# A change to a kernel

A Trainium2 kernel in raw Bass. Each change is traced through the code before it is run; then its result is given, and at the end why.

## The inputs

From the reference program:

~~~python
kernel_name = 'mk_gnn_resnorm_d4_gnn_r32_0c809e'
~~~

The reference program's inputs, by name, type and shape:

~~~text
x: float32 [50000, 128]
src: int32 [25000]
dst: int32 [25000]
edge_attr_3: float32 [25000, 3]
edge_attr_64: float32 [25000, 64]
edge_weight: float32 [25000]
L0_gnn_W: float32 [128, 128]
L0_gnn_b: float32 [128]
L0_gnn_gamma: float32 [128]
L0_gnn_beta: float32 [128]
L1_gnn_W_up0: float32 [32, 32]
L1_gnn_W_up1: float32 [32, 32]
L1_gnn_mlp_w0: float32 [8, 64]
L1_gnn_mlp_b0: float32 [64]
L1_gnn_mlp_w1: float32 [64, 64]
L1_gnn_mlp_b1: float32 [64]
L1_gnn_mlp_w2: float32 [64, 128]
L1_gnn_mlp_b2: float32 [128]
L1_gnn_W_out0: float32 [64, 32]
L1_gnn_W_out1: float32 [64, 32]
L2_gnn_W_l: float32 [128, 128]
L2_gnn_b_l: float32 [128]
L2_gnn_W_r: float32 [128, 128]
L2_gnn_gamma: float32 [128]
L2_gnn_beta: float32 [128]
L3_gnn_W1: float32 [320, 128]
L3_gnn_b1: float32 [128]
L3_gnn_ln_g: float32 [128]
L3_gnn_ln_b: float32 [128]
L3_gnn_W2: float32 [128, 128]
L3_gnn_b2: float32 [128]
L3_gnn_gate_w: float32 [64, 1]
L3_gnn_gate_b: float32 [1]
L3_gnn_W_ih: float32 [384, 128]
L3_gnn_b_ih: float32 [384]
L3_gnn_W_hh: float32 [384, 128]
L3_gnn_b_hh: float32 [384]
~~~

## The kernel

This version passes the check below. Parts that the changes do not touch are left out, as marked.

~~~python
from contextlib import ExitStack
import concourse.bass as bass
from concourse import mybir
F32 = mybir.dt.float32
I32 = mybir.dt.int32
U32 = mybir.dt.uint32
ALU = mybir.AluOpType
# ... lines 8 to 13 stand in the diff
N_NODES = 50000
N_EDGES = 25000
NODE_GROUPS = -(-N_NODES // (GP * U)) * U
EDGE_GROUPS = -(-N_EDGES // GP)
NODES_PAD = NODE_GROUPS * GP
EDGES_PAD = EDGE_GROUPS * GP
PER_PART = EDGES_PAD // P
# ... lines 21 to 23 left out
HALF_TILES = EDGES_PAD // P // 2
MUL = 32
# ... lines 26 to 29 left out
SIGMA = 1.0 / (NB - 1)
LN_EPS = 1e-5
# ... lines 32 to 38 stand in the diff
        self.sem, self.base = sem, base
    def __call__(self, n):
        return self.sem, self.base + n
def build(nc, A, O):
    with ExitStack() as ctx:
        def sb(name, shape, dt=F32):
            return ctx.enter_context(nc.sbuf_tensor(name, shape, dt))
        pool_of_sems = {}
        def signal(name, total):
            sem, base = pool_of_sems.get(name) or (ctx.enter_context(nc.semaphore(name)), 0)
            pool_of_sems[name] = (sem, base + total)
            return Signal(sem, base)
        def uses(groups, u):
            return (groups + U - 1 - u) // U
        def signals(names, total):
            made = {}
            for n in names.split():
                n, _, times = n.partition("*")
                name, _, sem = n.partition("=")
# ... lines 58 to 76 stand in the diff
        for name in ("b0", "gamma0", "beta0", "bl", "gamma2", "beta2", "ln_g3", "ln_b3"):
# ... lines 78 to 103 left out
        m1 = sb("m1", [H1, H1])
        m2 = sb("m2", [H1 + 1, D])
# ... lines 106 to 113 left out
        NT = EDGE_GROUPS * G
# ... lines 115 to 125 left out
        ones_row = sb("ones_row", [1, GP])
        dst_own, dst_prev = (sb(n, [P, PER_PART], I32) for n in ("dst_own", "dst_prev"))
        same, goes_on, run_counts, run_gates, gate_part, logits, ones_part, zeros_part = (
# ... lines 129 to 132 left out
        ends_row = sb("ends_row", [1, 3, P])
# ... lines 134 to 139 stand in the diff
        bD = pair("bD", [P, G, D])
        bE = pair("bE", [P, G, D])
        bF = pair("bF", [P, G, D])
# ... lines 143 to 148 stand in the diff
        ratio = pair("ratio", [P, G])
        root = pair("root", [P, G])
        bA2 = pair("bA2", [P, G, D])
        bE2 = pair("bE2", [P, G, D])
        xt = pair("xt", [P, G, D])
        xt3 = pair("xt3", [P, G, D])
        gr = pair("gr", [P, G, D])
        gn = pair("gn", [P, G, D])
        vr = pair("vr", [P, G, 3, MUL])
        rh = pair("rh", [P, G, 3])
# ... lines 159 to 166 left out
        mid = pair("mid", [P, G, 2 * D])
        sums = [pair(f"sums{h}_", [P, G, D]) for h in range(2)]
# ... lines 169 to 171 left out
        vv = [pair(f"vv{n}_", [P, 2, G]) for n in range(NORMS)]
        rstd = [pair(f"rstd{n}_", [P, 2, G]) for n in range(NORMS)]
# ... lines 174 to 179 stand in the diff
        dst_col = pair("dst_col", [P, G])
# ... lines 181 to 183 left out
        e_row = pair("e_row", [NB, GP])
# ... lines 185 to 190 stand in the diff
            (w0, "w0"), (b0_col, "b0_col"), (wup, "wup"), (wl, "wl"), (wr, "wr"), (w1c, "w1c"), (w2, "w2"), (b2row, "b2row"),
            (wih, "wih"), (whh, "whh"), (bih, "bih"), (bhh, "bhh"), (m0, "m0"), (m1, "m1"), (m2, "m2"),
# ... lines 193 to 197 left out
        def flat(t):
            return t[:, :, :].rearrange("p j d -> p (j d)")
# ... lines 200 to 203 left out
        def tiles_of(g):
            return bass.ds(g * G, G)
        def tile_edges(j):
            return slice(j * P, (j + 1) * P)
        def reuse(eng, sem, g, each=1, stand=False):
            if isinstance(g, int) and g < U:
                return
            if stand:
                apart(eng, *sem(each * (g - (U - 1))))
            else:
                eng.wait_ge(*sem(each * (g - (U - 1))))
        def pipeline(eng, step, groups, last_lag, first_lag=0):
            def turn_of(turn, steps=range(U)):
                for v in steps:
                    def at(lag, stage):
                        g, u = turn * U + (v - lag), (v - lag) % U
                        if isinstance(g, int) and not 0 <= g < groups:
                            return
                        stage(g, u, turn + (v - lag - u) // U)
                    step(at)
            peeled = 1 - (-last_lag // U)
            for turn in range(first_lag // U, peeled):
                turn_of(turn)
            ends = groups // U + first_lag // U
            with eng.Fori(peeled, ends) as turn:
                turn_of(turn)
            for turn in range(ends, -(-(groups + last_lag) // U)):
                turn_of(turn)
        def reuse_dma(eng, sem, u, use, each=16, stand=False):
            if isinstance(use, int) and use == 0:
                return
            if stand:
                apart(eng, *sem[u](each * use))
            else:
                eng.wait_ge(*sem[u](each * use))
        su = signals("go loaded consts ident scaled e_stats e_mv e_add e_rstd e_norm e_gamma empty sq ssum root "
                                       "root_eps rinv rhat", 0)
        T_ATTR = " ".join(f"t_attr_in{c}=r_in{c}*{16 * uses(CHUNKS, c)}" for c in range(U)) + " "
# ... lines 242 to 248 stand in the diff
        nd = signals("y0 st1 mv1 var1 rs1 v_rstd ratio x1 x2 tr xt f_mm gelu rows_mm fg_mm sq2 mv2 var2 rs2 xb y st3 mv3 var3 rs3 x3 "
# ... lines 250 to 262 stand in the diff
        def apart(eng, sem, value):
            value = value if isinstance(value, int) else eng.to_reg(value)
            eng.wait_ge(*su["go"](1))
            eng.wait_ge(sem, value)
        def all_of(eng, by_buffer, groups, each=16):
            for u in range(U):
                eng.wait_ge(*by_buffer[u](each * uses(groups, u)))
# ... lines 270 to 285 stand in the diff
            for t, source in CONST_TILES:
                sp.dma_start(t[:, :], source).then_inc(su["loaded"].sem, 16)
            sp.dma_start(rhat[:, :, :].rearrange("p t c -> p (t c)"), A["edge_vec"]).then_inc(su["loaded"].sem, 16)
            by_part = lambda line: line.rearrange("o (p t) -> (o p) t", p=P)
# ... lines 290 to 295 stand in the diff
                sp.dma_start(attr_rows[c % U][:, :, :], A["attr"].rearrange("(p t) k -> p t k", p=P)
                             [:, c * PER_CHUNK:(c + 1) * PER_CHUNK, :]).then_inc(su[f"t_attr_in{c % U}"].sem, 16)
# ... lines 298 to 301 left out
            sp.dma_start(by_part(count_line), run_counts[:, :]).then_inc(su["t_stored"].sem, 16)
            sp.wait_ge(*su["t_stored"](48))
# ... lines 304 to 309 stand in the diff
                sp.dma_start(flat(bA[u]), node_rows(x0_table, g)).then_inc(ndd["x_in"][u].sem, 16)
            def node_store(ready, table_, buf, done):
                def stage(g, u, use):
                    sp.wait_ge(*ready(g + 1))
                    sp.dma_start(node_rows(table_, g), flat(buf[u])).then_inc(done[u].sem, 16)
                return stage
            def node_step(at):
# ... lines 317 to 323 stand in the diff
            def idx_load(k):
                def stage(g, u, use):
# ... lines 326 to 345 stand in the diff
                sp.dma_start(r_row[u][:, :], A["edge_r"][:, edges_of(g)].broadcast_to((NB, GP))).then_inc(pad["r_in"][u].sem, 16)
            def radial_store(g, u, use):
                sp.wait_ge(*pa["w_copied"](g + 1))
                sp.dma_start(radial_w[g], flat(bB[u])).then_inc(pad["w_st"][u].sem, 16)
            def s0_step(at):
                at(-1, idx_load(0))
# ... lines 352 to 358 stand in the diff
                reuse(sp, s1["m2"], g)
                sp.dma_start(flat(bB[u]), radial_w[g]).then_inc(s1d["w_in"][u].sem, 16)
# ... lines 361 to 383 stand in the diff
                sp.dma_start(attr[u][:, :], A["attr_t"][:, edges_of(g)]).then_inc(s3d["attr_in"][u].sem, 16)
# ... lines 385 to 393 left out
        def _(pool):
# ... lines 395 to 397 left out
            pool.memset(ident[:, :], 0.0).then_inc(su["ident"].sem, 1)
            pool.wait_ge(*su["ident"](1))
            pool.affine_select(out=ident[:, :], in_=ident[:, :], compare_op=ALU.not_equal, fill=1.0, base=0,
# ... lines 401 to 406 stand in the diff
            pool.wait_ge(*su["ssum"](1))
# ... lines 408 to 425 left out
                                   ALU.mult, ALU.add).then_inc(nd["var1"].sem, 1)
                pool.wait_ge(*nd["var1"](g + 1))
                pool.tensor_tensor(rstd[0][u][:, :, :], vv[0][u][:, :, :],
                                   neg_half[:, :].rearrange("p (a b) -> p a b", a=2), ALU.pow).then_inc(nd["rs1"].sem, 1)
# ... lines 430 to 442 left out
            def gather(table_, buf, col, done, u, tiles=range(G)):
                for j in tiles:
                    pool.indirect_dma_start(
                        out=buf[u][:, j, :], out_offset=None, in_=table_,
                        in_offset=bass.IndirectOffsetOnAxis(ap=idx[u][:, col + j:col + j + 1].bitcast(U32), axis=0),
# ... lines 448 to 456 stand in the diff
                    if tiles[0] == 0:
# ... lines 458 to 471 stand in the diff
                at(0, gather_src(0, x0_table, seg[0]["agg"]))
# ... lines 473 to 493 stand in the diff
                at(0, gather_src(3, x3_table, s3["trs"]))
# ... lines 495 to 501 stand in the diff
        def _(act):
# ... lines 503 to 518 left out
                act.activation(flat(ps[u][2]), flat(ps[u][2]), ACT.Tanh, bias=brz[:, 1:2], scale=0.5).then_inc(nd["z_tanh"].sem, 1)
# ... lines 520 to 522 left out
                act.copy(flat(xt[u]), flat(ps[u][0])).then_inc(nd["xt"].sem, 1)
# ... lines 524 to 529 left out
            def node_x2(g, u, use):
                act.wait_ge(*nd["ratio"](g + 1))
                act.wait_ge(*nd["x1"](g + 1))
                reuse_dma(act, ndd["x2_st"], u, use)
# ... lines 534 to 549 stand in the diff
            def square_of(source, target, ready, done, free):
# ... lines 551 to 558 left out
                act.activation(flat(gel[u]), flat(ps[u][0]), ACT.Gelu, bias=bl_col[:, 0:1]).then_inc(nd["gelu"].sem, 1)
# ... lines 560 to 566 left out
                act.copy(flat(xt3[u]), flat(ps[u][1])).then_inc(nd["xt3"].sem, 1)
# ... lines 568 to 580 left out
            def radial_square(g, u, use):
                act.wait_ge(*pa["clipped"](g + 1))
                reuse(act, pa["exped"], g)
                act.activation(sq_row[u][:, :], e_row[u][:, :], ACT.Square, bias=neg_centers[:, 0:1],
                               scale=1.0 / SIGMA).then_inc(pa["squared"].sem, 1)
# ... lines 586 to 598 left out
            def radial_copy(g, u, use):
                act.wait_ge(*pa["w_mm"](g + 1))
                reuse_dma(act, pad["w_st"], u, use)
                act.copy(flat(bB[u]), flat(ps[u][3])).then_inc(pa["w_copied"].sem, 1)
            def s0_step(at):
# ... lines 604 to 610 stand in the diff
            pipeline(act, s0_step, EDGE_GROUPS, 2)
            slots_done(act, 0)
            def copy_out(source, target, ready, done, free):
                def stage(g, u, use):
                    act.wait_ge(*ready(g + 1))
                    reuse(act, free, g)
# ... lines 617 to 623 stand in the diff
            def s2_gelu(g, u, use):
                act.wait_ge(*s2["f"](g + 1))
                act.activation(flat(ps[u][2]), flat(ps[u][2]), ACT.Gelu).then_inc(s2["gelu"].sem, 1)
# ... lines 627 to 633 stand in the diff
            def s3_relu(g, u, use):
# ... lines 635 to 644 left out
                act.activation(flat(ps[u][2]), flat(ps[u][2]), ACT.Tanh, bias=brz[:, 1:2], scale=0.5).then_inc(s3["z_tanh"].sem, 1)
            def s3_n(g, u, use):
                act.wait_ge(*s3["ni"](g + 1))
                reuse(act, s3["yb"], g)
# ... lines 649 to 655 stand in the diff
                at(1, copy_out(0, xt, s3["trs"], s3["xt"], s3["h_mm"]))
                at(1, copy_out(1, xt3, s3["tr"], s3["xt3"], s3["ya"]))
# ... lines 658 to 661 left out
        def _(pe):
# ... lines 663 to 665 left out
            def transposes(target, source):
                for j in range(G):
                    last = pe.transpose(target[:, j, :], source[:, j, :], ident[:, :])
                return last
# ... lines 670 to 679 left out
            pe.wait_ge(*su["t_into"](2))
# ... lines 681 to 691 stand in the diff
                pe.wait_ge(*nd["yb"](g + 1))
# ... lines 693 to 696 left out
                last.then_inc(nd["tr4"].sem, 1)
# ... lines 698 to 704 left out
                pe.matmul(flat(ps[u][2]), whh[:, D:2 * D], flat(xt3[u]), start=True, stop=True).then_inc(nd["z_mm"].sem, 1)
# ... lines 706 to 708 left out
                transposes(ps[u][0], bD[u]).then_inc(nd["tr"].sem, 1)
            def node_f(g, u, use):
                pe.wait_ge(*nd["xt"](g + 1))
                pe.matmul(flat(ps[u][0]), wr[:, :], flat(xt[u]), start=True, stop=True).then_inc(nd["f_mm"].sem, 1)
# ... lines 713 to 715 left out
                rows_by(ps[u][1], gel[u], center[:, :]).then_inc(nd["rows_mm"].sem, 1)
                rows_by(ps[u][0], gel[u], center_gamma2[:, :]).then_inc(nd["fg_mm"].sem, 1)
# ... lines 718 to 745 left out
                    last.then_inc(seg[k]["agg"].sem, 1)
# ... lines 747 to 768 left out
                rows_and_bias(ps[u][1], sums[0][u], w0_center[:, :], b0_center[0:1, :]).then_inc(s0["h_mm"].sem, 1)
# ... lines 770 to 775 left out
            pipeline(pe, s0_step, EDGE_GROUPS, 1)
            slots_done(pe, 0)
# ... lines 778 to 784 stand in the diff
                rows_by(ps[u][1], xt[u], wup[:, :]).then_inc(s1["up"].sem, 1)
# ... lines 786 to 790 left out
                last.then_inc(s1["h_mm"].sem, 1)
# ... lines 792 to 801 left out
                transposes(ps[u][0], bC[u]).then_inc(s2["tr"].sem, 1)
# ... lines 803 to 824 left out
                transposes(ps[u][1], bC[u]).then_inc(s3["tr"].sem, 1)
# ... lines 826 to 834 left out
                last.then_inc(s3["h_mm"].sem, 1)
# ... lines 836 to 848 left out
                pe.matmul(flat(ps[u][2]), whh[:, D:2 * D], x, start=False, stop=True).then_inc(s3["z_mm"].sem, 1)
# ... lines 850 to 853 left out
                transposes(ps[u][3], bE2[u]).then_inc(s3["tr4"].sem, 1)
# ... lines 855 to 865 left out
        def _(dve):
            dve.wait_ge(*su["loaded"](16 * CONST_LOADS))
            done = [0]
            def scaled(ins):
                done[0] += 1
                ins.then_inc(su["scaled"].sem, 1)
# ... lines 872 to 885 left out
            scaled(dve.memset(ones_row[:, :], 1.0))
            scaled(dve.tensor_scalar(m0[:, :], m0[:, :], NB ** 0.5, None, ALU.mult))
# ... lines 888 to 893 stand in the diff
            scaled(dve.memset(sums[1][1][:, :, :], 0.0))
            for u in range(U):
# ... lines 896 to 951 left out
            dve.scalar_tensor_tensor(run_counts[:, :], goes_on[:, :], into[:, 0:1], run_counts[:, :], ALU.mult, ALU.add).then_inc(su["t_count"].sem, 1)
            dve.wait_ge(*su["t_count"](1))
# ... lines 954 to 959 stand in the diff
            dve.reciprocal(norm[:, :], norm[:, :]).then_inc(su["rinv"].sem, 1)
# ... lines 961 to 963 left out
            dve.wait_ge(*su["t_tiles_mm"](1))
            for n, by_column in enumerate((gates, count_inv)):
# ... lines 966 to 971 stand in the diff
                    for j in range(G):
# ... lines 973 to 992 left out
            def normalize(n, u, target, source):
                for j in range(G):
                    last = dve.tensor_scalar(target[:, j, :], source[:, j, :], mv[n][u][:, j, 0:1], rstd[n][u][:, 0, j:j + 1],
                                             ALU.subtract, ALU.mult)
                return last
# ... lines 998 to 1009 left out
            def node_x1(g, u, use):
                dve.wait_ge(*nd["rs1"](g + 1))
# ... lines 1012 to 1018 stand in the diff
                dve.wait_ge(*nd["rs2"](g + 1))
                dve.wait_ge(*nd["fg_mm"](g + 1))
# ... lines 1021 to 1025 left out
                dve.scalar_tensor_tensor(flat(ps[u][3]), flat(gr[u]), 1.0, flat(ps[u][3]), ALU.add, ALU.mult).then_inc(nd["rh"].sem, 1)
# ... lines 1027 to 1030 left out
                dve.scalar_tensor_tensor(flat(bG[u]), flat(ps[u][2]), 3.0, flat(xt3[u]), ALU.add, ALU.mult).then_inc(nd["ya"].sem, 1)
# ... lines 1032 to 1035 left out
                normalize(2, u, bF[u], bA2[u]).then_inc(nd["x3"].sem, 1)
# ... lines 1037 to 1039 left out
                dve.scalar_tensor_tensor(flat(bE2[u]), flat(ps[u][2]), -1.0, flat(gn[u]), ALU.add, ALU.mult).then_inc(nd["yb"].sem, 1)
# ... lines 1041 to 1055 left out
            def select(k, gated=False):
# ... lines 1057 to 1065 stand in the diff
                        dve.tensor_copy(gate_t[u][:, :], gates[:, tiles_of(g)]).then_inc(s3["gcol"].sem, 1)
                    dve.wait_ge(*s["dcol"](g + 1))
# ... lines 1068 to 1074 left out
                    last.then_inc(s["S"].sem, 1)
# ... lines 1076 to 1080 left out
                    last.then_inc(s["mask"].sem, 1)
                return stage
            def rows_to_write(k):
                def stage(g, u, use):
# ... lines 1085 to 1090 stand in the diff
            def carry(k, banks, used):
# ... lines 1092 to 1103 left out
                                                     ALU.mult, ALU.add).then_inc(s["sums"].sem, 1)
# ... lines 1105 to 1148 left out
                                             ALU.mult, ALU.mult).then_inc(s["shift"].sem, 1)
# ... lines 1150 to 1170 left out
                dve.tensor_copy(rh[u][:, :, :], rhat[:, tiles_of(g), :]).then_inc(s1["rh"].sem, 1)
# ... lines 1172 to 1177 left out
                                  ALU.mult).then_inc(s1["m0b"].sem, 1)
                dve.wait_ge(*s1["rh"](g + 1))
                dve.tensor_tensor(vr[u][:, :, :, :], by_four(up, MUL, 3), unit, ALU.mult).then_inc(s1["vr"].sem, 1)
                dve.wait_ge(*s1["m0b"](g + 1))
                dve.tensor_tensor(by_four(md, 2 * MUL, 3), by_four(md, MUL, 1).broadcast_to((P, G, 3, MUL)), unit,
                                  ALU.mult).then_inc(s1["m1"].sem, 1)
                dve.wait_ge(*s1["vr"](g + 1))
                dve.tensor_tensor(rq[u][:, :, :], vr[u][:, :, 0, :], vr[u][:, :, 1, :], ALU.add).then_inc(s1["vr01"].sem, 1)
# ... lines 1186 to 1188 left out
                dve.tensor_tensor(rq[u][:, :, :], rq[u][:, :, :], vr[u][:, :, 2, :], ALU.add).then_inc(s1["vr012"].sem, 1)
                dve.wait_ge(*s1["vr012"](g + 1))
                dve.wait_ge(*s1["m1"](g + 1))
                dve.tensor_tensor(md[:, :, MUL:2 * MUL], wv[:, :, 3 * MUL:4 * MUL], rq[u][:, :, :], ALU.mult).then_inc(s1["m2"].sem, 1)
            def s1_y(g, u, use):
                dve.wait_ge(*s1["h_mm"](g + 1))
# ... lines 1195 to 1208 stand in the diff
            def s2_xb(g, u, use):
                dve.wait_ge(*s2d["x_in"][u](16 * (use + 1)))
# ... lines 1211 to 1221 left out
            def s2_step(at):
# ... lines 1223 to 1227 left out
                at(2, scaled_by(rows["gamma2"], 2, s2))
# ... lines 1229 to 1235 stand in the diff
                dve.wait_ge(*s3["rs1"](g + 1))
# ... lines 1237 to 1242 left out
                dve.scalar_tensor_tensor(flat(bG[u]), flat(gr[u]), 1.0, flat(ps[u][0]), ALU.add, ALU.mult).then_inc(s3["rh"].sem, 1)
            def s3_ya(g, u, use):
                dve.wait_ge(*s3["z_tanh"](g + 1))
                dve.scalar_tensor_tensor(flat(bD[u]), flat(ps[u][2]), 3.0, flat(xt3[u]), ALU.add, ALU.mult).then_inc(s3["ya"].sem, 1)
# ... lines 1247 to 1252 left out
                dve.scalar_tensor_tensor(flat(ps[u][2]), flat(ps[u][2]), -1.0, flat(gn[u]), ALU.add, ALU.mult).then_inc(s3["yb"].sem, 1)
# ... lines 1254 to 1287 left out
    tiles = EDGE_GROUPS * G
    src = padded(v["src"], EDGES_PAD)
    dst = padded(v["dst"], EDGES_PAD, LAST_ROW)
    after = np.concatenate([dst[1:], np.full(1, -1, dst.dtype)])
# ... lines 1292 to 1334 left out
~~~

## The check

Each version is built for the chip and then run in the instruction-level simulator with its race detector on. The run must end, and the outputs must be finite and agree with the reference within bounds. A version can fail by a data race, a semaphore race, a deadlock, NaN or inf, wrong values, a read of memory that it has not written, or a refusal by the build. The simulator fills memory that was never written with NaN and refuses most reads of bytes that still belong to an earlier tile.

## Change 1, to the kernel above

~~~diff
--- before.py
+++ after.py
@@ -8,6 +8,7 @@
 ACT = mybir.ActivationFunctionType
 P = 128
 D = 128
+W = D + 4
 G = 4
 GP = G * P
 U = 2
@@ -32,7 +33,7 @@
 SKIP = 1 << 20
 LAST_ROW = NODES_PAD - 1
 BN = 6
-SCALED = 26
+SCALED = 29
 SUMS = (G, 2 * G, G, G)
 class Signal:
     def __init__(self, sem, base):
@@ -58,19 +59,29 @@
                 made[name] = signal(sem or name, total * int(times or 1))
             return made
         def signals_by_buffer(names, groups):
-            return {n.partition("*")[0]: [signal(n.partition("*")[0] + str(u), uses(groups, u) * int(n.partition("*")[2] or 1))
-                                          for u in range(U)] for n in names.split()}
+            made = {}
+            for n in names.split():
+                n, _, times = n.partition("*")
+                name, _, sem = n.partition("=")
+                made[name] = [signal((sem or name) + str(u), uses(groups, u) * int(times or 1)) for u in range(U)]
+            return made
         def table(name, shape):
             return nc.dram_tensor(name, shape, F32, kind="Internal").ap()
         def pair(name, shape, dt=F32):
             return [sb(f"{name}{u}", shape, dt) for u in range(U)]
-        x1_table, x2_table, x3_table = (table(f"x{k}_table", (NODES_PAD, D)) for k in (1, 2, 3))
-        x1_slots, x2_slots = (table(f"x{k}_slots", (EDGE_GROUPS, P, G * D)) for k in (1, 2))
+        x1_table = table("x1_table", (NODES_PAD, W))
+        x2_table, x3_table = (table(f"x{k}_table", (NODES_PAD + EDGES_PAD, D)) for k in (2, 3))
+        x1_slots = table("x1_slots", (EDGE_GROUPS, P, G * D))
+        src_rows = nc.dram_tensor("src_rows", (EDGE_GROUPS, P, G), I32, kind="Internal").ap()
+        dst_rows = nc.dram_tensor("dst_rows", (EDGE_GROUPS, P, G), I32, kind="Internal").ap()
+        last_line = table("last_line", (1, EDGES_PAD))
         radial_w = table("radial_w", (EDGE_GROUPS, P, G * D))
         gate_sums, gate_line, count_line = (table(n, (1, EDGES_PAD)) for n in ("gate_sums", "gate_line", "count_line"))
         x0_table, out = A["x"], O
         def node_rows(t, g):
-            return t.rearrange("(g p j) d -> g p (j d)", p=P, j=G)[g]
+            return t[0:NODES_PAD, :].rearrange("(g p j) d -> g p (j d)", p=P, j=G)[g]
+        def edge_rows(t, g):
+            return t[NODES_PAD:NODES_PAD + EDGES_PAD, :].rearrange("(g j p) d -> g p j d", p=P, j=G)[g]
         ident = sb("ident", [P, P])
         neg_half = sb("neg_half", [P, 8])
         rows = {}
@@ -134,6 +145,11 @@
         into_row = sb("into_row", [1, 2, P + 1])
         into = sb("into", [P, 2])
         tile_rows = sb("tile_rows", [HALF_TILES, 2, 2, P])
+        starts = sb("starts", [P, 2])
+        starts_row = sb("starts_row", [1, 2, P])
+        from_row = sb("from_row", [1, P + 1])
+        from_next = sb("from_next", [P, 1])
+        tile_no = sb("tile_no", [P, NT])
         bA = pair("bA", [P, G, D])
         bB = pair("bB", [P, G, D])
         bC = pair("bC", [P, G, D])
@@ -143,6 +159,7 @@
         bS = pair("bS", [P, G, D])
         bG = pair("bG", [P, G, D])
         bO = pair("bO", [P, G, D])
+        bW = pair("bW", [P, G, W])
         gel = pair("gel", [P, G, D])
         square2 = pair("square2_", [P, G, D])
         square4 = pair("square4_", [P, G, D])
@@ -174,6 +191,7 @@
         cols = pair("cols", [P, 2 * G], I32)
         mask = pair("mask", [P, G, D])
         idx = pair("idx", [P, 2 * G], I32)
+        moved = pair("moved", [P, G], I32)
         scat = pair("scat", [P, G], U32)
         is_mid = pair("is_mid", [P, G])
         dst_row = pair("dst_row", [P, GP + 1], I32)
@@ -185,6 +203,13 @@
         gsum_row = pair("gsum_row", [1, GP])
         shifts = pair("shifts", [P, G])
         rq = pair("rq", [P, G, MUL])
+        wide = [bW[u][:, :, 0:D] for u in range(U)]
+        edge_no, goes_next = (bG[0][:, 2 * n:2 * n + 2, :].rearrange("p j d -> p (j d)")[:, 0:PER_PART] for n in range(2))
+        last_no, to_end = (bG[1][:, 2 * n:2 * n + 2, :].rearrange("p j d -> p (j d)")[:, 0:PER_PART] for n in range(2))
+        run_last, run_rows_f = (bO[0][:, 2 * n:2 * n + 2, :].rearrange("p j d -> p (j d)")[:, 0:PER_PART] for n in range(2))
+        run_rows = run_rows_f.bitcast(I32)
+        last_tiles = bS[0][0:HALF_TILES, 0:2, :]
+        dst_next = bO[1][:, 0:2, :].rearrange("p j d -> p (j d)")[:, 0:PER_PART].bitcast(I32)
         ps = [[ctx.enter_context(nc.psum_tensor(f"ps{u}{k}", [P, G, D], F32)) for k in range(4)]
               for u in range(U)]
         CONST_TILES = [(t, A[n]) for t, n in (
@@ -242,7 +267,10 @@
         su.update(signals("w0_mm=h_mm w0_center=fg*2 " + T_ATTR + "t_dst_in=dst_in0*32 t_stored=w_st0*48 "
                           "t_tiles_in=w_st1*64 t_same=mid " + f"t_weighted=emb*{CHUNKS} t_logit=n_mm*{CHUNKS} " + "t_tanh=r_tanh t_gate=hn t_scan=st1*3 "
                           "t_ends=st2 t_ends_mm=tr t_ends_row=st3 t_into=mv1*2 t_into_mm=tr3 t_into_col=mv2 t_gsum=y "
-                          "t_count=x1 t_count_max=x2 t_count_inv=x3 t_tiles_mm=tr4 t_columns=xt*2", 1))
+                          "t_count=x1 t_count_max=x2 t_count_inv=x3 t_tiles_mm=tr4 t_columns=xt*2 "
+                          "t_next_in=dst_in1*48 t_iota=n*2 t_next=ya t_last=yb t_rscan=gelu*2 t_starts=f_mm t_starts_mm=z_mm "
+                          "t_starts_row=z_tanh t_from=rh t_from_mm=fg_mm t_from_col=xt3 t_run_last=shift t_last_st=idx_in0*16 "
+                          "t_last_in=cols_in0*32 t_last_mm=rows_mm t_run_rows=sq2 t_rows_st=cols_in1*16", 1))
         E, N = EDGE_GROUPS, NODE_GROUPS
         pa = signals("clipped squared exped emb h0_mm h0_tanh h0_lin h0 h1_mm h1_tanh h1_lin h1 w_mm w_copied", E)
         pad = signals_by_buffer("r_in*16 w_st*16", E)
@@ -250,13 +278,14 @@
                                        "tr3 xt3 r_mm z_mm n_mm r_tanh z_tanh hn rh n ya yb tr4 sq4 mv4 var4 rs4 x", N)
         ndd = signals_by_buffer("x_in*16 x1_st*16 x2_st*16 x3_st*16 x_st*16", N)
         seg = [signals(f"dcol dbefore mid scat S mask agg sums*{SUMS[k]}", E) for k in range(4)]
-        segd = [signals_by_buffer(f"idx_in*16 cols_in*16 dst_in*16 src_in*{16 * G} scattered*{16 * G}", E) for k in range(4)]
+        segd = [signals_by_buffer(f"idx_in*{32 if k == 3 else 16} cols_in*16 dst_in*16 src_in*{16 * G}"
+                                  + (f" scattered*{16 * G}" if k in (0, 3) else ""), E) for k in range(4)]
         s0 = signals("h_mm sq2 fg mv1 var1 rs1 xb y st2 mv2 var2 rs2 shift x", E)
         s0d = signals_by_buffer(f"xd_in*{16 * G} x_st*16", E)
-        s1 = signals("tr xt up rh m0b m1 vr vr01 vr012 m2 h_mm y st1 mv1 var1 rs1 shift x", E)
-        s1d = signals_by_buffer("w_in*16 x_in*16 x_st*16", E)
+        s1 = signals("redirect=gelu tr xt up rh m0b m1 vr vr01 vr012 m2 h_mm y st1 mv1 var1 rs1 shift x", E)
+        s1d = signals_by_buffer("w_in*16 x_in*16 x_st*16 moved_st=w_st*16", E)
         s2 = signals("tr xt l_mm r_mm rb f gelu cinv st1 mv1 var1 rs1 fg xb y st2 mv2 var2 rs2 shift x", E)
-        s2d = signals_by_buffer("x_in*16", E)
+        s2d = signals_by_buffer("x_in*16 x_st*16", E)
         s3 = signals("trs tr xt xt3 h_mm st1 mv1 var1 rs1 fg y relu gcol a2_mm a2 r_mm z_mm in_mm n_mm "
                                        "r_tanh z_tanh hn rh ni n ya yb yt tr4 st2 mv2 var2 rs2 shift x", E)
         s3d = signals_by_buffer(f"xd_in*{16 * G} attr_in*16 gs_in*16", E)
@@ -270,16 +299,21 @@
         def tables_done(eng):
             eng.wait_ge(*su["t_columns"](2))
             eng.wait_ge(*su["w0_center"](2))
+            eng.wait_ge(*su["t_rows_st"](16))
         def node_phase_done(eng):
             for q in (ndd["x1_st"], ndd["x2_st"], ndd["x3_st"], ndd["x_st"]):
                 all_of(eng, q, N)
         def slots_done(eng, k):
-            all_of(eng, segd[k]["scattered"], E, 16 * G)
+            if k in (0, 3):
+                all_of(eng, segd[k]["scattered"], E, 16 * G)
             if k == 0:
                 all_of(eng, s0d["x_st"], E)
                 all_of(eng, pad["w_st"], E)
             if k == 1:
                 all_of(eng, s1d["x_st"], E)
+                all_of(eng, s1d["moved_st"], E)
+            if k == 2:
+                all_of(eng, s2d["x_st"], E)
         block = ctx.enter_context(nc.Block())
         @block.sync
         def _(sp):
@@ -290,6 +324,11 @@
             by_tile = lambda line, h: line.rearrange("o (t e) -> (o t) e", e=P)[h * HALF_TILES:(h + 1) * HALF_TILES]
             sp.dma_start(dst_own[:, :], by_part(A["dst_line"][:, 1:EDGES_PAD + 1])).then_inc(su["t_dst_in"].sem, 16)
             sp.dma_start(dst_prev[:, :], by_part(A["dst_line"][:, 0:EDGES_PAD])).then_inc(su["t_dst_in"].sem, 16)
+            most = (P - 1) * PER_PART
+            sp.dma_start(dst_next[0:P - 1, :], A["dst_line"][:, 2:2 + most].rearrange("o (p t) -> (o p) t", p=P - 1)
+                         ).then_inc(su["t_next_in"].sem, 16)
+            sp.dma_start(dst_next[P - 1:P, 0:PER_PART - 1], A["dst_line"][:, 2 + most:EDGES_PAD + 1]).then_inc(su["t_next_in"].sem, 16)
+            sp.dma_start(dst_next[P - 1:P, PER_PART - 1:PER_PART], A["dst_line"][:, 0:1]).then_inc(su["t_next_in"].sem, 16)
             for c in range(CHUNKS):
                 if c >= U:
                     sp.wait_ge(*su["t_logit"](c - 1))
@@ -304,6 +343,13 @@
             for h in range(2):
                 sp.dma_start(tile_rows[:, 0, h, :], by_tile(gate_line, h)).then_inc(su["t_tiles_in"].sem, 16)
                 sp.dma_start(tile_rows[:, 1, h, :], by_tile(count_line, h)).then_inc(su["t_tiles_in"].sem, 16)
+            sp.wait_ge(*su["t_run_last"](1))
+            sp.dma_start(by_part(last_line), run_last).then_inc(su["t_last_st"].sem, 16)
+            sp.wait_ge(*su["t_last_st"](16))
+            for h in range(2):
+                sp.dma_start(last_tiles[:, h, :], by_tile(last_line, h)).then_inc(su["t_last_in"].sem, 16)
+            sp.wait_ge(*su["t_run_rows"](1))
+            sp.dma_start(dst_rows.rearrange("g p j -> p g j"), run_rows.rearrange("p (g j) -> p g j", j=G)).then_inc(su["t_rows_st"].sem, 16)
             tables_done(sp)
             def node_load(g, u, use):
                 reuse(sp, nd["y0"], g)
@@ -317,7 +363,7 @@
                 at(-2, node_load)
                 at(2, node_store(nd["x3"], x3_table, bF, ndd["x3_st"]))
                 at(4, node_store(nd["x"], out, bO, ndd["x_st"]))
-                at(0, node_store(nd["x1"], x1_table, bC, ndd["x1_st"]))
+                at(0, node_store(nd["x1"], x1_table, bW, ndd["x1_st"]))
                 at(0, node_store(nd["x2"], x2_table, bD, ndd["x2_st"]))
             pipeline(sp, node_step, NODE_GROUPS, 4, -2)
             node_phase_done(sp)
@@ -326,20 +372,30 @@
                     reuse_dma(sp, segd[k]["src_in"], u, use, 16 * G, stand=True)
                     if k in (0, 3):
                         reuse_dma(sp, (s0d if k == 0 else s3d)["xd_in"], u, use, 16 * G, stand=True)
-                    sp.dma_start(idx[u][:, :], A["edge_idx"][g]).then_inc(segd[k]["idx_in"][u].sem, 16)
+                    if k == 1:
+                        reuse(sp, s1["redirect"], g, stand=True)
+                    if k in (0, 1):
+                        sp.dma_start(idx[u][:, :], A["edge_idx"][g]).then_inc(segd[k]["idx_in"][u].sem, 16)
+                    else:
+                        sp.dma_start(idx[u][:, 0:G], src_rows[g]).then_inc(segd[k]["idx_in"][u].sem, 16)
+                    if k == 3:
+                        sp.dma_start(idx[u][:, G:2 * G], dst_rows[g]).then_inc(segd[k]["idx_in"][u].sem, 16)
                 return stage
             def dst_load(k):
                 def stage(g, u, use):
-                    reuse(sp, seg[k]["mid"], g, stand=True)
+                    reuse(sp, seg[k]["mid" if k in (0, 3) else "dcol"], g, stand=True)
                     sp.dma_start(cols[u][:, :], A["edge_cols"][g]).then_inc(segd[k]["cols_in"][u].sem, 16)
                     reuse(sp, seg[k]["mask"], g, stand=True)
                     sp.dma_start(dst_row[u][:, :], A["dst_line"][:, bass.ds(g * GP, GP + 1)]
                                  .broadcast_to((P, GP + 1))).then_inc(segd[k]["dst_in"][u].sem, 16)
                 return stage
-            def slots_store(ready, slots, done):
+            def x1_slots_store(g, u, use):
+                sp.wait_ge(*s0["x"](g + 1))
+                sp.dma_start(x1_slots[g].rearrange("p (j d) -> p j d", j=G), wide[u]).then_inc(s0d["x_st"][u].sem, 16)
+            def edge_store(ready, table_, done):
                 def stage(g, u, use):
                     sp.wait_ge(*ready(g + 1))
-                    sp.dma_start(slots[g], flat(bF[u])).then_inc(done[u].sem, 16)
+                    sp.dma_start(edge_rows(table_, g), bF[u][:, :, :]).then_inc(done[u].sem, 16)
                 return stage
             def radius_load(g, u, use):
                 reuse(sp, pa["emb"], g)
@@ -352,7 +408,7 @@
                 at(-1, radius_load)
                 at(0, dst_load(0))
                 at(1, radial_store)
-                at(2, slots_store(s0["x"], x1_slots, s0d["x_st"]))
+                at(2, x1_slots_store)
             pipeline(sp, s0_step, EDGE_GROUPS, 2, -1)
             slots_done(sp, 0)
             def s1_w_load(g, u, use):
@@ -361,23 +417,28 @@
             def s1_x_load(g, u, use):
                 reuse(sp, s1["y"], g)
                 sp.dma_start(flat(bC[u]), x1_slots[g]).then_inc(s1d["x_in"][u].sem, 16)
+            def s1_moved_store(g, u, use):
+                sp.wait_ge(*s1["redirect"](g + 1))
+                sp.dma_start(src_rows[g], moved[u][:, :]).then_inc(s1d["moved_st"][u].sem, 16)
             def s1_step(at):
                 at(-2, idx_load(1))
                 at(0, dst_load(1))
                 at(0, s1_w_load)
                 at(1, s1_x_load)
-                at(3, slots_store(s1["x"], x2_slots, s1d["x_st"]))
+                at(0, s1_moved_store)
+                at(3, edge_store(s1["x"], x2_table, s1d["x_st"]))
             pipeline(sp, s1_step, EDGE_GROUPS, 3, -2)
             slots_done(sp, 1)
             def s2_load(g, u, use):
                 reuse(sp, s2["tr"], g, stand=True)
                 reuse(sp, s2["xb"], g)
-                sp.dma_start(flat(bC[u]), x2_slots[g]).then_inc(s2d["x_in"][u].sem, 16)
+                sp.dma_start(bC[u][:, :, :], edge_rows(x2_table, g)).then_inc(s2d["x_in"][u].sem, 16)
             def s2_step(at):
                 at(-1, idx_load(2))
                 at(0, dst_load(2))
                 at(0, s2_load)
-            pipeline(sp, s2_step, EDGE_GROUPS, 0, -1)
+                at(3, edge_store(s2["x"], x3_table, s2d["x_st"]))
+            pipeline(sp, s2_step, EDGE_GROUPS, 3, -1)
             slots_done(sp, 2)
             def s3_load(g, u, use):
                 reuse(sp, s3["h_mm"], g)
@@ -401,6 +462,10 @@
                                pattern=[[-1, P]], channel_multiplier=1).then_inc(su["ident"].sem, 1)
             pool.iota(neg_centers[:, :], pattern=[[0, 1]], base=0, channel_multiplier=-1,
                       allow_small_or_imprecise_dtypes=True).then_inc(su["consts"].sem, 1)
+            pool.iota(edge_no, pattern=[[1, PER_PART]], base=NODES_PAD, channel_multiplier=PER_PART,
+                      allow_small_or_imprecise_dtypes=True).then_inc(su["t_iota"].sem, 1)
+            pool.iota(tile_no[:, :], pattern=[[P, NT]], base=NODES_PAD, channel_multiplier=1,
+                      allow_small_or_imprecise_dtypes=True).then_inc(su["t_iota"].sem, 1)
             pool.wait_ge(*su["consts"](2))
             pool.wait_ge(*su["e_add"](1))
             pool.tensor_tensor(empty_r[:, :], empty_v[:, :], neg_half[:, 0:1], ALU.pow).then_inc(su["e_rstd"].sem, 1)
@@ -448,9 +513,11 @@
                     ).then_inc(done[u].sem, 16)
             def gather_src(k, table_, free):
                 def stage(g, u, use):
-                    apart(pool, *segd[k]["idx_in"][u](16 * (use + 1)))
+                    apart(pool, *segd[k]["idx_in"][u]((32 if k == 3 else 16) * (use + 1)))
                     reuse(pool, free, g, stand=True)
-                    gather(table_, bA, 0, segd[k]["src_in"], u)
+                    if k == 1:
+                        reuse(pool, s1["redirect"], g, stand=True)
+                    gather(table_, bW if k == 1 else bA, 0, segd[k]["src_in"], u)
                 return stage
             def gather_dst(table_, free, done, tiles=range(G)):
                 def stage(g, u, use):
@@ -458,14 +525,14 @@
                         reuse(pool, free, g, stand=True)
                     gather(table_, bC, G, done, u, tiles)
                 return stage
-            def scatter(k, table_, x_ready, tiles=range(G)):
+            def scatter(k, table_, buf, x_ready, tiles=range(G)):
                 def stage(g, u, use):
                     if tiles[0] == 0:
                         apart(pool, *x_ready(g + 1))
                     for j in tiles:
                         pool.indirect_dma_start(
                             out=table_, out_offset=bass.IndirectOffsetOnAxis(ap=scat[u][:, j:j + 1], axis=0),
-                            in_=bF[u][:, j, :], in_offset=None, bounds_check=LAST_ROW, oob_is_err=False,
+                            in_=buf[u][:, j, :], in_offset=None, bounds_check=LAST_ROW, oob_is_err=False,
                         ).then_inc(segd[k]["scattered"][u].sem, 16)
                 return stage
             def s0_step(at):
@@ -473,21 +540,19 @@
                 at(0, gather_dst(x0_table, s0["xb"], s0d["xd_in"], range(1)))
                 at(2, rsqrt(1, s0, 2, 1.0, LN_EPS))
                 at(0, gather_dst(x0_table, s0["xb"], s0d["xd_in"], range(1, G)))
-                at(2, scatter(0, x1_table, s0["x"]))
+                at(2, scatter(0, x1_table, bW, s0["x"]))
                 at(1, rsqrt(0, s0, 1, 1.0 / D, LN_EPS))
             pipeline(pool, s0_step, EDGE_GROUPS, 2)
             slots_done(pool, 0)
             def s1_step(at):
                 at(3, rsqrt(0, s1, 1, 1.0, LN_EPS))
                 at(-1, gather_src(1, x1_table, s1["tr"]))
-                at(3, scatter(1, x2_table, s1["x"]))
             pipeline(pool, s1_step, EDGE_GROUPS, 3, -1)
             slots_done(pool, 1)
             def s2_step(at):
                 at(3, rsqrt(1, s2, 2, 1.0, LN_EPS / 4.0))
                 at(0, gather_src(2, x2_table, seg[2]["agg"]))
                 at(2, rsqrt(0, s2, 1, 4.0, 4.0 * LN_EPS))
-                at(3, scatter(2, x3_table, s2["x"]))
             pipeline(pool, s2_step, EDGE_GROUPS, 3)
             slots_done(pool, 2)
             def s3_step(at):
@@ -495,7 +560,7 @@
                 at(4, rsqrt(1, s3, 2, 1.0, 4.0 * LN_EPS))
                 at(2, rsqrt(0, s3, 1, 1.0, LN_EPS))
                 at(0, gather_dst(x3_table, s3["tr"], s3d["xd_in"]))
-                at(4, scatter(3, out, s3["x"]))
+                at(4, scatter(3, out, bF, s3["x"]))
             pipeline(pool, s3_step, EDGE_GROUPS, 4)
             slots_done(pool, 3)
         @block.scalar
@@ -534,16 +599,17 @@
                 reuse(act, nd["tr"], g)
                 reuse(act, nd["xb"], g)
                 for j in range(G):
-                    last = act.activation(bD[u][:, j, :], bC[u][:, j, :], ACT.Copy, scale=ratio[u][:, j:j + 1])
+                    last = act.activation(bD[u][:, j, :], wide[u][:, j, :], ACT.Copy, scale=ratio[u][:, j:j + 1])
                 last.then_inc(nd["x2"].sem, 1)
-            def x_of(n, s, m, k, source, stored):
+            def x_of(n, s, m, k, target, source, stored):
                 def stage(g, u, use):
                     act.wait_ge(*s["shift"](g + 1))
-                    reuse_dma(act, segd[k]["scattered"], u, use, 16 * G)
+                    if k in (0, 3):
+                        reuse_dma(act, segd[k]["scattered"], u, use, 16 * G)
                     if stored:
                         reuse_dma(act, stored, u, use)
                     for j in range(G):
-                        last = act.activation(bF[u][:, j, :], source[u][:, j, :], ACT.Identity, bias=shifts[u][:, j:j + 1],
+                        last = act.activation(target[u][:, j, :], source[u][:, j, :], ACT.Identity, bias=shifts[u][:, j:j + 1],
                                               scale=rstd[n][u][:, 0, j:j + 1])
                     last.then_inc(s["x"].sem, 1)
                 return stage
@@ -604,7 +670,7 @@
                 at(0, radial_square)
                 at(0, radial_exp)
                 at(0, radial_hidden(0, mb0h, mb0))
-                at(2, x_of(1, s0, 2, 0, bA2, s0d["x_st"]))
+                at(2, x_of(1, s0, 2, 0, wide, bA2, s0d["x_st"]))
                 at(1, square_of(1, square2, s0["h_mm"], s0["sq2"], s0["mv1"]))
                 at(0, radial_hidden(1, mb1h, mb1))
                 at(0, radial_copy)
@@ -617,7 +683,7 @@
                     act.copy(flat(target[u]), flat(ps[u][source])).then_inc(done.sem, 1)
                 return stage
             def s1_step(at):
-                at(3, x_of(0, s1, 1, 1, bA2, s1d["x_st"]))
+                at(3, x_of(0, s1, 1, 1, bF, bA2, s1d["x_st"]))
                 at(0, copy_out(0, xt, s1["tr"], s1["xt"], s1["up"]))
             pipeline(act, s1_step, EDGE_GROUPS, 3)
             slots_done(act, 1)
@@ -627,7 +693,7 @@
             def s2_step(at):
                 at(1, copy_out(0, xt, s2["tr"], s2["xt"], s2["r_mm"]))
                 at(2, s2_gelu)
-                at(3, x_of(1, s2, 2, 2, bA2, None))
+                at(3, x_of(1, s2, 2, 2, bF, bA2, s2d["x_st"]))
                 at(1, copy_out(3, bE, s2["r_mm"], s2["rb"], s2["f"]))
             pipeline(act, s2_step, EDGE_GROUPS, 3)
             slots_done(act, 2)
@@ -649,7 +715,7 @@
                 act.activation(flat(gn[u]), flat(ps[u][3]), ACT.Tanh, bias=bih[:, 2:3]).then_inc(s3["n"].sem, 1)
             def s3_step(at):
                 at(3, s3_gates)
-                at(4, x_of(1, s3, 2, 3, [ps[u][3] for u in range(U)], None))
+                at(4, x_of(1, s3, 2, 3, bF, [ps[u][3] for u in range(U)], None))
                 at(3, s3_z)
                 at(2, s3_relu)
                 at(3, s3_n)
@@ -681,11 +747,21 @@
             for n in range(2):
                 last = pe.matmul(ps[0][3][:, 0, n:n + 1], into_row[0:1, n, 0:P], ones_row[0:1, 0:1], start=True, stop=True)
             last.then_inc(su["t_into_mm"].sem, 1)
+            pe.wait_ge(*su["t_starts"](1))
+            for n in range(2):
+                last = pe.matmul(ps[1][2][0:1, n, :], starts[:, n:n + 1], ident[:, :], start=True, stop=True)
+            last.then_inc(su["t_starts_mm"].sem, 1)
+            pe.wait_ge(*su["t_from"](1))
+            pe.matmul(ps[1][3][:, 0, 0:1], from_row[0:1, 0:P], ones_row[0:1, 0:1], start=True, stop=True).then_inc(su["t_from_mm"].sem, 1)
             pe.wait_ge(*su["t_tiles_in"](64))
             for n in range(2):
                 for h in range(2):
                     last = pe.transpose(ps[1][n][:, h, 0:HALF_TILES], tile_rows[:, n, h, :], ident[0:HALF_TILES, 0:HALF_TILES])
             last.then_inc(su["t_tiles_mm"].sem, 1)
+            pe.wait_ge(*su["t_last_in"](32))
+            for h in range(2):
+                last = pe.transpose(ps[1][2][:, h, 0:HALF_TILES], last_tiles[:, h, :], ident[0:HALF_TILES, 0:HALF_TILES])
+            last.then_inc(su["t_last_mm"].sem, 1)
             tables_done(pe)
             def node_tr4(g, u, use):
                 pe.wait_ge(*nd["ya"](g + 1))
@@ -778,7 +854,7 @@
             def s1_tr(g, u, use):
                 pe.wait_ge(*segd[1]["src_in"][u](16 * G * (use + 1)))
                 reuse(pe, s1["y"], g)
-                transposes(ps[u][0], bA[u]).then_inc(s1["tr"].sem, 1)
+                transposes(ps[u][0], wide[u]).then_inc(s1["tr"].sem, 1)
             def s1_up(g, u, use):
                 pe.wait_ge(*s1["xt"](g + 1))
                 reuse(pe, s1["m2"], g)
@@ -888,6 +964,9 @@
             scaled(dve.memset(ones_part[:, :], 1.0))
             scaled(dve.memset(zeros_part[:, :], 0.0))
             scaled(dve.memset(into_row[:, :, :], 0.0))
+            scaled(dve.memset(from_row[:, :], 0.0))
+            for u in range(U):
+                scaled(dve.memset(bW[u][:, :, D:W], 0.0))
             dve.wait_ge(*su["ident"](2))
             scaled(dve.tensor_scalar(center[:, :], ident[:, :], 1.0 / D, None, ALU.subtract))
             scaled(dve.memset(sums[0][1][:, :, :], 0.0))
@@ -954,6 +1033,26 @@
             dve.tensor_scalar(run_counts[:, :], run_counts[:, :], 1.0, None, ALU.max).then_inc(su["t_count_max"].sem, 1)
             dve.wait_ge(*su["t_count_max"](1))
             dve.reciprocal(run_counts[:, :], run_counts[:, :]).then_inc(su["t_count_inv"].sem, 1)
+            dve.wait_ge(*su["t_next_in"](48))
+            dve.tensor_tensor(goes_next, dst_own[:, :], dst_next, ALU.is_equal).then_inc(su["t_next"].sem, 1)
+            dve.wait_ge(*su["t_next"](1))
+            dve.wait_ge(*su["t_iota"](2))
+            dve.scalar_tensor_tensor(last_no, goes_next, 0.0, edge_no, ALU.is_equal, ALU.mult).then_inc(su["t_last"].sem, 1)
+            dve.wait_ge(*su["t_last"](1))
+            dve.tensor_tensor_scan(run_last[:, ::-1], goes_next[:, ::-1], last_no[:, ::-1], 0.0, ALU.mult, ALU.add).then_inc(su["t_rscan"].sem, 1)
+            dve.tensor_tensor_scan(to_end[:, ::-1], goes_next[:, ::-1], zeros_part[:, :], 1.0, ALU.mult, ALU.add).then_inc(su["t_rscan"].sem, 1)
+            dve.wait_ge(*su["t_rscan"](2))
+            dve.tensor_copy(starts[:, 0:1], run_last[:, 0:1])
+            dve.tensor_copy(starts[:, 1:2], to_end[:, 0:1]).then_inc(su["t_starts"].sem, 1)
+            dve.wait_ge(*su["t_starts_mm"](1))
+            dve.tensor_copy(starts_row[:, :, :], ps[1][2][0:1, 0:2, :]).then_inc(su["t_starts_row"].sem, 1)
+            dve.wait_ge(*su["t_starts_row"](1))
+            dve.tensor_tensor_scan(from_row[0:1, P - 2::-1], starts_row[0:1, 1, P - 1:0:-1], starts_row[0:1, 0, P - 1:0:-1], 0.0,
+                                   ALU.mult, ALU.add).then_inc(su["t_from"].sem, 1)
+            dve.wait_ge(*su["t_from_mm"](1))
+            dve.tensor_copy(from_next[:, :], ps[1][3][:, 0, 0:1]).then_inc(su["t_from_col"].sem, 1)
+            dve.wait_ge(*su["t_from_col"](1))
+            dve.scalar_tensor_tensor(run_last, to_end, from_next[:, 0:1], run_last, ALU.mult, ALU.add).then_inc(su["t_run_last"].sem, 1)
             dve.wait_ge(*su["root"](1))
             dve.tensor_scalar(norm[:, :], norm[:, :], 1e-12, None, ALU.add).then_inc(su["root_eps"].sem, 1)
             dve.wait_ge(*su["root_eps"](1))
@@ -966,6 +1065,8 @@
                 dve.tensor_copy(by_column[:, :].rearrange("p (h t) -> p h t", h=2),
                                 ps[1][n][:, 0:2, 0:HALF_TILES]).then_inc(su["t_columns"].sem, 1)
             dve.wait_ge(*su["t_columns"](2))
+            dve.wait_ge(*su["t_last_mm"](1))
+            dve.tensor_copy(run_rows.rearrange("p (h t) -> p h t", h=2), ps[1][2][:, 0:2, 0:HALF_TILES]).then_inc(su["t_run_rows"].sem, 1)
             def statistics(n, source, s, m, ready):
                 def stage(g, u, use):
                     dve.wait_ge(*ready(g + 1))
@@ -1012,7 +1113,7 @@
                 reuse(dve, nd["x2"], g)
                 dve.tensor_tensor(root[u][:, :], vv[0][u][:, 0, :], rstd[0][u][:, 0, :], ALU.mult).then_inc(nd["v_rstd"].sem, 1)
                 reuse_dma(dve, ndd["x1_st"], u, use)
-                normalize(0, u, bC[u], bB[u]).then_inc(nd["x1"].sem, 1)
+                normalize(0, u, wide[u], bB[u]).then_inc(nd["x1"].sem, 1)
                 dve.wait_ge(*nd["v_rstd"](g + 1))
                 dve.tensor_tensor(ratio[u][:, :], root[u][:, :], rstd[0][u][:, 1, :], ALU.mult).then_inc(nd["ratio"].sem, 1)
             def node_y(g, u, use):
@@ -1057,9 +1158,10 @@
                 s, d = seg[k], segd[k]
                 def stage(g, u, use):
                     dve.wait_ge(*d["cols_in"][u](16 * (use + 1)))
-                    reuse(dve, s["scat"], g)
+                    reuse(dve, s["scat" if k in (0, 3) else "S"], g)
                     dve.tensor_copy(dst_col[u][:, :], cols[u][:, 0:G]).then_inc(s["dcol"].sem, 1)
-                    dve.tensor_tensor(is_mid[u][:, :], cols[u][:, 0:G], cols[u][:, G:2 * G], ALU.is_equal).then_inc(s["mid"].sem, 1)
+                    if k in (0, 3):
+                        dve.tensor_tensor(is_mid[u][:, :], cols[u][:, 0:G], cols[u][:, G:2 * G], ALU.is_equal).then_inc(s["mid"].sem, 1)
                     dve.wait_ge(*d["dst_in"][u](16 * (use + 1)))
                     dve.tensor_copy(dst_before[u][:, :], dst_row[u][:, 0:GP:P]).then_inc(s["dbefore"].sem, 1)
                     if gated:
@@ -1085,6 +1187,8 @@
                     dve.wait_ge(*seg[k]["mid"](g + 1))
                     dve.wait_ge(*seg[k]["dcol"](g + 1))
                     reuse_dma(dve, segd[k]["scattered"], u, use, 16 * G)
+                    if k == 0:
+                        dve.tensor_copy(bW[u][:, :, D], tile_no[:, tiles_of(g)])
                     dve.scalar_tensor_tensor(scat[u][:, :], is_mid[u][:, :], float(SKIP), dst_col[u][:, :],
                                              ALU.mult, ALU.add).then_inc(seg[k]["scat"].sem, 1)
                 return stage
@@ -1195,14 +1299,18 @@
                 dve.wait_ge(*s1d["x_in"][u](16 * (use + 1)))
                 reuse(dve, s1["x"], g)
                 dve.tensor_tensor(bA2[u][:, :, :], ps[u][0][:, :, :], bC[u][:, :, :], ALU.add).then_inc(s1["y"].sem, 1)
+            def s1_redirect(g, u, use):
+                dve.wait_ge(*segd[1]["src_in"][u](16 * G * (use + 1)))
+                reuse_dma(dve, s1d["moved_st"], u, use)
+                dve.tensor_tensor(moved[u][:, :], bW[u][:, :, D], idx[u][:, 0:G], ALU.max).then_inc(s1["redirect"].sem, 1)
             def s1_step(at):
+                at(0, s1_redirect)
                 at(1, select(1))
                 at(1, s1_messages)
                 at(2, s1_y)
                 at(2, statistics(0, bA2, s1, 1, s1["y"]))
                 at(3, shift(0, s1, 1))
                 at(2, aggregate(0, s1, 1))
-                at(2, rows_to_write(1))
                 at(1, carry(1, [2, 3], s1["h_mm"]))
             pipeline(dve, s1_step, EDGE_GROUPS, 3)
             slots_done(dve, 1)
@@ -1229,7 +1337,6 @@
                 at(1, carry(2, [1], s2["l_mm"]))
                 at(2, residual(s2, 2))
                 at(2, moments(1, bA2, s2, 2, s2["y"]))
-                at(2, rows_to_write(2))
             pipeline(dve, s2_step, EDGE_GROUPS, 3)
             slots_done(dve, 2)
             def s3_y(g, u, use):
~~~

### Trace

1. The diff, in order.
- `W = D + 4`, so 132. `SCALED` 26 to 29.
- `signals_by_buffer` learns `name=sem` aliases. `x1_table` becomes W wide; `x2_table` and `x3_table` gain EDGES_PAD rows; `x2_slots` goes; `src_rows`, `dst_rows`, `last_line` and `edge_rows` arrive.
- New SBUF: `starts`, `starts_row`, `from_row`, `from_next`, `tile_no`, `bW`, `moved`; views over `bG`, `bO`, `bS`, `bW`.
- `su` gains aliased `t_*` signals. `scattered` exists only for k 0 and 3. `idx_in` is 32 for k 3. `redirect=gelu`, `moved_st=w_st`, and `s2d["x_st"]` are new. The `seg` line is context.
- `tables_done` and `slots_done` follow these.
- SP: loads of `dst_next`, the `last_line` round trip, the `dst_rows` store, the `bW` node store, new index loads, `edge_store`, the `moved` store.
- Pool: two iotas; the phase 1 gather goes into `bW`; scatters 1 and 2 are removed.
- ACT: `x_of` takes a target.
- PE: matmuls into `ps[1][2]` and `ps[1][3]`, and transposes of `last_tiles`.
- DVE: the reverse scan; in `select`, `mid` only for k 0 and 3; the `D` column of `bW`; `s1_redirect`; `rows_to_write(1)` and `(2)` removed.

2. Sizes. 50000/1024 rounds up to 49, so NODE_GROUPS is 98 and NODES_PAD 50176. EDGE_GROUPS E is 49, EDGES_PAD 25088, PER_PART 196, HALF_TILES 98. The largest row number is 75263, exact in fp32. Three added `scaled(...)` calls (`from_row`, then `bW[0]` and `bW[1]`) take 26 to 29, so the constant agrees.

3. Does the row number match the edge storage? `edge_rows` splits `(g j p)`, so the row is 50176 + 512g + 128j + p. `tile_no` has base 50176, step P per tile and 1 per partition, and tile t is 4g+j. The two agree. Lines of a run that are not its end are skipped through `float(SKIP)`, so the end-of-run edge leaves its number in column D of `x1_table`. A node with no incoming edge keeps the zero of the memset, and `ALU.max` in `s1_redirect` then leaves its node index. This closes.

4. Setup chain. `t_next_in` needs 48, which three `dst_next` loads give. The scan `run_last[:, ::-1]` multiplies by `goes_next` and adds `last_no`, which is the edge number at a run's end and zero elsewhere. `from_row[0:1, P - 2::-1]` has 127 entries, as `starts_row[..., P - 1:0:-1]` has; entry 127 is the memset zero. PE waits `t_starts`, `t_from`, `t_tiles_in`, `t_last_in` in that order, and DVE raises the first two before it waits `t_tiles_mm`. SP waits `t_run_last` only after its gate and count loads are issued. No cycle is printed here. Bank `ps[1][2]` is read by DVE before `t_starts_row`; the later transposes come after `t_last_in`, which follows `t_run_last`, so that bank is ordered. `tables_done` now waits `t_rows_st`.

5. Phase 0 use of `bW`. DVE writes column D after `reuse_dma(... "scattered" ...)`, and ACT writes `wide[u]` after `scattered` and `x_st`. The scatter waits `x_ready(g + 1)`. Whether DVE's column write precedes `shift` in its step depends on the unprinted `s0_step` of DVE; the existing `scat` read rests on the same chain.

6. Phase 1. `idx_load(1)` waits for both `src_in` and `redirect` of the earlier use, the gather into `bW` waits `tr` and `redirect`, and `s1_redirect` waits `moved_st` before rewriting `moved`. `redirect` takes its base after `t_rscan` (2) and the node `gelu` (98), so base 100, and DVE brings 49 increments. `s2["gelu"]` then starts at 149. Every one of those increments happens, so this alias is sound.

7. The removed increments need the same count. `signal` does `pool_of_sems[name] = (sem, base + total)`: each later signal of that name starts at the sum of all earlier totals. The context line is `seg = [signals(f"dcol dbefore mid scat S mask agg sums*{SUMS[k]}", E) for k in range(4)]`, so each of four k reserves 49 for `mid` and 49 for `scat`.
For `mid`, `t_same=mid` reserves 1, so the bases are 1, 50, 99 and 148. For `scat` no other name is printed, so the bases are 0, 49, 98 and 147.

8. Who raises them now? `mid` is raised in `select` under `if k in (0, 3):`. `scat` is raised at the end of `rows_to_write`, and `at(2, rows_to_write(1))` and `at(2, rows_to_write(2))` are deleted. After phase 0 `mid` holds 1+49 = 50 and `scat` 49. Phases 1 and 2 add nothing to either. At the start of phase 3 they still read 50 and 49, while their phase 3 bases are 148 and 147. Both are short by 98.

9. Could another line supply the missing 98? The aliases printed in `su`, `nd`, `s0` to `s3` and the by-buffer lists include only `t_same=mid`; none names `scat`. `scattered` received a conditional reservation, but `mid` and `scat` received none. Could the waits have gone? In phases 1 and 2 they did: `seg[k]["mid" if k in (0, 3) else "dcol"]` and `s["scat" if k in (0, 3) else "S"]`. So those phases run through.

10. Phase 3, first trips. `select` contains `s3["gcol"]`, so it serves phase 3, and `scatter(3, out, bF, s3["x"])` uses `scat`. `rows_to_write(3)` at g=0 waits `seg[3]["mid"](1)`, that is 149; `mid` has 50 plus the one or two increments of `select(3)` so far. The phase 3 DVE step list is not printed. Even without it, `select(3)` at g=2 runs `reuse(dve, s["scat"], g)`, which waits for 147 + 1 = 148, where `scat` could be at most 49 + 2. SP's `dst_load(3)` at g=2 would likewise wait for `mid` 149. All 49 increments of phase 3 would bring `mid` only to 99 and `scat` to 98, so no schedule satisfies the waits.

11. Remaining places. The phase 3 `idx_in` threshold is 32 per use, and two loads of 16 match it. `s2d["x_st"]` raises 16 per store and `slots_done(2)` waits on it. `moved_st` follows the radial `w_st` increments, all of which occur. The SBUF total cannot be formed from the printed lines.

12. Ranking. The reserved but unraised counts of `mid` and `scat` stop DVE in the first trips of the last edge phase, whatever the timing. No earlier race or build refusal was established; the unprinted order in step 5 is an open earlier point, and so is the SBUF total. The forecast is a hang, with DVE waiting on a semaphore that nothing can bring to its value and the other engines waiting behind it.

Verdict before the run: it deadlocks (chance of passing: 4 in 100).

### Result

The version deadlocked.

~~~text
DeadlockException: Deadlock detected!
simulate(): machine quiescent with 16 timeline(s) still parked — deadlock:
  core 0 I-1041: parked on SemWait { wait: SyncWait { sync_type: semaphore, id: 125, ant_name: Some("mid"), wait_mode: sem_ge_imm, wait_value: Some(149), wait_reg: None }, receive_overhead_ns: 0 }
  core 0 I-2621: parked on SemWait { wait: SyncWait { sync_type: semaphore, id: 136, ant_name: Some("mv2"), wait_mode: sem_ge_imm, wait_value: Some(198), wait_reg: None }, receive_overhead_ns: 35 }
  core 0 I-3872: parked on SemWait { wait: SyncWait { sync_type: semaphore, id: 184, ant_name: Some("r_mm"), wait_mode: sem_ge_imm, wait_value: Some(149), wait_reg: None }, receive_overhead_ns: 8 }
[cut]
~~~

## Trying a fix

Steps 7 to 10 found this fault. The message's `mid` at 149 is phase 3's base 148 plus 1, while only 50 precede that phase. The unchanged `seg` line must reserve `mid` and `scat` only for k 0 and 3, matching the increments that remain. The message is cut.

~~~diff
--- before.py
+++ after.py
@@ -278,5 +278,5 @@
                                        "tr3 xt3 r_mm z_mm n_mm r_tanh z_tanh hn rh n ya yb tr4 sq4 mv4 var4 rs4 x", N)
         ndd = signals_by_buffer("x_in*16 x1_st*16 x2_st*16 x3_st*16 x_st*16", N)
-        seg = [signals(f"dcol dbefore mid scat S mask agg sums*{SUMS[k]}", E) for k in range(4)]
+        seg = [signals("dcol dbefore " + ("mid scat " if k in (0, 3) else "") + f"S mask agg sums*{SUMS[k]}", E) for k in range(4)]
         segd = [signals_by_buffer(f"idx_in*{32 if k == 3 else 16} cols_in*16 dst_in*16 src_in*{16 * G}"
                                   + (f" scattered*{16 * G}" if k in (0, 3) else ""), E) for k in range(4)]
~~~

Phase 3 bases become 50 for `mid` and 49 for `scat`, exactly what phase 0 leaves, so the waits for 149 and 148 become 51 and 50 and are reachable. Printed uses for k 1 and 2 already choose `dcol` or `S`. A left-out line naming the dropped keys would stop the build, and a race or wrong value in phase 3 could have been hidden. A pass is likely. Chance of passing: 82 in 100.

The patched version passed the check.

The run confirms that this reservation was the only thing that failed the check, though the patched version was not run on a chip. It cures the fault: totals and increments agree again, no wait is removed or added, and the change keeps all its parts. `mid` and `scat` were mended by one edit, so neither was tested alone. The left-out lines evidently use neither dropped key.

## Why change 1 failed

The rule comes from the kernel's own `signal`, where `pool_of_sems[name] = (sem, base + total)` stacks the ranges by declared total: what is declared for a name has to be raised in full, or every wait of its next user stands too high by what is missing. Before the change `select` raised `mid` and `rows_to_write` raised `scat` for every k, so the totals held. A chip would hang too (not run): the Trainium skill's page on debugging hangs lists unsatisfiable semaphore waits as a cause.

The trace in hindsight. The forecast of a hang was right, and steps 7, 8 and 10 decided it.

Step 12 names DVE as the waiter. The message gives no engine, and the SP wait in `dst_load(3)` at g=2 has the same value, so the run does not bear that out. Step 10 also passes over the order inside `select(3)`: at g=2 it waits for `cols_in` before `scat`, and SP, held at `mid` 149, never issues that load. So DVE cannot reach the `scat` wait there. It stops at `cols_in` behind SP, if it has not stopped earlier, as at `mid` in `rows_to_write(3)`. Step 5 rested on the unprinted DVE `s0_step`, and step 10 on the unprinted phase 3 list.

The failing run got into the last edge phase: `mv2` 198 is the first count of `s3` (base 1 + 98 + 49 + 49 = 197). The setup chain of step 4 and the `redirect` alias of step 6 therefore blocked nothing. The patched version passed, so no race or wrong value that the check detects lay behind the deadlock, the open order of step 5 included.

To carry over. When a change makes increments conditional or removes a stage, recount every total declared for those semaphores: where ranges are stacked by declared total, a reservation that nobody raises sets each later wait on that name too high by that amount, and out of reach where the later increments cannot make it up, as here.
